# A change to a kernel

A Trainium2 kernel in raw Bass. Each change is traced through the code before it is run; then its result is given, and at the end why.

## The inputs

From the reference program:

~~~python
kernel_name = 'mk_audio_tower_d1_tok_audfeat4096_r4_b67b80'
~~~

The reference program's inputs, by name, type and shape:

~~~text
x: float32 [32, 256, 256]
L0_tok_W_proj: float32 [1024, 1024]
L0_tok_b_proj: float32 [1024]
L0_tok_ln_g: float32 [1024]
L0_tok_ln_b: float32 [1024]
L0_tok_W_wgen: float32 [1024, 40]
L0_tok_b_wgen: float32 [40]
L0_tok_W_ff: float32 [1024, 1024]
L0_tok_b_ff: float32 [1024]
L0_attn_w_qkv: float32 [1536, 1024]
L0_attn_b_qkv: float32 [1536]
L0_attn_w_o: float32 [1024, 512]
L0_attn_b_o: float32 [1024]
L0_ffn_up: float32 [16, 64, 256]
L0_ffn_down: float32 [16, 256, 64]
L0_ffn_perm: int32 [1024]
~~~

## The kernel

This version passes the check below. Parts that the changes do not touch are left out, as marked.

~~~python
import concourse.bass as bass
from concourse import mybir
from contextlib import ExitStack
BATCH, FRAMES, CHANNELS, STRIDE = 32, 256, 256, 4
SEQ = FRAMES // STRIDE
D = CHANNELS * STRIDE
TOKENS = BATCH * SEQ
P = 128
KB = D // P
N = 512
CH = TOKENS // N
TILES = N // P
TAPS, CONV_HEADS = 5, 8
LOGITS = TAPS * CONV_HEADS
PART = 512
HEAD = 64
PAIRS = PART // P
FF_HEADS, FF_IN, FF_MID = 16, 64, 256
# ... lines 19 to 23 left out
UNITS = TILES * CONV_HEADS
LINE = SEQ * UNITS
SEQ_ROWS = SEQ + TAPS - 1
BAND = P * 2192
def audio_tower(nc, x_t, w_proj, w_ff, w_gen, w_qkv_t, w_o_t, up, down, vecs, perm, *outs):
# ... lines 29 to 37 left out
    with ctx:
        base = (nc.sbuf_base + 63) // 64 * 64
        def place(name, shape, dt, at):
            return nc.alloc_sbuf_tensor_at(name, shape, dt, offset=base + at)
        def sem(name):
            return ctx.enter_context(nc.semaphore(name))
        KIB = 1024
        R1, R2, CONST = 0, 64 * KIB, 128 * KIB
        STAGE = CONST + 7 * KIB
        LNT = STAGE + 8 * KIB
        E = LNT + 10 * KIB
        ident = place("ident", [P, P], F32, CONST)
        fold = place("fold", [P, LOGITS], F32, CONST + 1792)
        mean_w = place("mean_w", [P, P], F32, CONST + 512)
        negs = place("negs", [P, SEQ], F32, CONST + 1024)
        vec = place("vec", [P, VECS], F32, CONST + 1536)
        valid = place("valid", [P, TAPS], F32, CONST + 1984)
        eps = place("eps", [P, 1], F32, CONST + 2016)
        rows = place("rows", [P, KB], I32, CONST + 2048)
        masked = place("masked", [P, SEQ], U8, CONST + 2176)
        maskf = place("maskf", [P, SEQ], F32, LNT)
        wg = place("wg", [P, KB, 2, LOGITS], F32R, CONST + 2304)
        smax = place("smax", [P, 2, TILES], F32, CONST + 4992)
        ssum = place("ssum", [P, 2, TILES], F32, CONST + 5056)
        mx5 = place("mx5", [P, UNITS], F32, CONST + 5120)
        su5 = place("su5", [P, UNITS], F32, CONST + 5248)
        lg5 = place("lg5", [P, UNITS, TAPS], F32, CONST + 5376)
        wk5 = place("wk5", [P, TAPS, UNITS], F32, CONST + 6016)
        rstd4 = place("rstd4", [P, TILES], F32, CONST + 6656)
# ... lines 67 to 76 left out
        mean3 = place("mean3", [P, N], F32, LNT + 8 * KIB)
        wp_h = place("wp_h", [P, KB, D], F32R, R1)
        wp_l = place("wp_l", [P, KB, D], F32R, R1 + 32 * KIB)
        xa_h = place("xa_h", [P, KB, N], F32R, E)
        xa_l = place("xa_l", [P, KB, N], F32R, E + 16 * KIB)
        xs = place("xs", [P, KB, N], F32, R2)
        ho = place("ho", [P, KB, N], F32, R2 + 16 * KIB)
        zero = place("zero", [P, BAND // P], F32, R2 + 48 * KIB)
        mean_t = place("mean_t", [P, N], F32, E + 52 * KIB)
        db0 = place("db0", [P, KB, N], F32, R2 + 32 * KIB)
        band0 = place("band0", [P, SEQ, UNITS], F32, R2 + 48 * KIB)
        wf_h = place("wf_h", [P, KB, D], F32R, R2)
        wf_l = place("wf_l", [P, KB, D], F32R, R2 + 32 * KIB)
        db_late = place("db_late", [P, KB, N], F32, R1)
        db_next = place("db_next", [P, KB, N], F32, R1 + 16 * KIB)
        db = [db0, db_next, db_next, db_late]
# ... lines 93 to 98 stand in the diff
        lg = place("lg", [2 * LOGITS, N], F32, E + 40 * KIB)
        mt = place("mt", [P, N], F32, E + 42 * KIB)
        rt = place("rt", [P, N], F32, E + 44 * KIB)
        res = place("res", [P, 2, N], F32, E + 46 * KIB)
        fo = [place(f"fo{i}", [P, N], F32, at)
              for i, at in enumerate((E + 50 * KIB, E + 52 * KIB, LNT + 2 * KIB, LNT + 4 * KIB))]
        sq0 = place("sq0", [P, 2, N], F32, E + 32 * KIB)
        dc = place("dc", [P, KB, N], F32, R1 + 16 * KIB)
        vv = place("vv", [P, TILES, PART], F32, R1)
        wk_h = place("wk_h", [P, KB, PART], F32R, R1 + 32 * KIB)
        wk_l = place("wk_l", [P, KB, PART], F32R, R1 + 48 * KIB)
# ... lines 110 to 116 left out
        xc_h = place("xc_h", [P, KB, N], F32R, E)
        xc_l = place("xc_l", [P, KB, N], F32R, E + 16 * KIB)
        qk = place("qk", [P, 2, N], F32, E + 32 * KIB)
        pr = place("pr", [P, 2, N // 2], F32, E + 40 * KIB)
        pt = place("pt", [P, 2, N // 2], F32, E + 44 * KIB)
        vo = place("vo", [P, N], F32, E + 52 * KIB)
# ... lines 123 to 127 left out
        vs = place("vs", [P, PAIRS, N], F32, E + 16 * KIB)
        vs0 = place("vs0", [P, PAIRS, N], F32, LNT)
        h2 = [place(f"h2_{i}", [P, KB, N], F32, E + 32 * i * KIB) for i in range(2)]
# ... lines 131 to 135 left out
        sq8 = place("sq8", [P, KB, N], F32, E + 16 * KIB)
        dd = place("dd", [P, KB, N], F32, R2 + 48 * KIB)
        mtd = [place(f"mtd{i}", [P, N], F32, at) for i, at in enumerate((E + 48 * KIB, R2 + 8 * KIB))]
        rtd = [place(f"rtd{i}", [P, N], F32, at) for i, at in enumerate((E + 50 * KIB, R2 + 10 * KIB))]
        bank = [ctx.enter_context(nc.psum_tensor(f"bank{i}", [P, N], F32)) for i in range(8)]
        LN_BANK = 6
        const_ld = sem("const_ld")
        masks_ok = sem("masks_ok")
        w_ld = [sem(f"w_ld{i}") for i in range(RAW)]
        ff_used = sem("ff_used")
        w_hi = sem("w_hi")
        w_lo_v = sem("w_lo_v")
        w_lo_g = sem("w_lo_g")
        wg_ok = sem("wg_ok")
        wg_mm, wg_cent, wg_hi, wg_lo = sem("wg_mm"), sem("wg_cent"), sem("wg_hi"), sem("wg_lo")
        zero_ok, band_zeroed = sem("zero_ok"), sem("band_zeroed")
        a_ld = [sem(f"a_ld{k}") for k in range(KB)]
        a_hi, a_lo, a_used, a_mm, a_ev = (sem(s) for s in ("a_hi", "a_lo", "a_used", "a_mm", "a_ev"))
        a_st = [sem(f"a_st{g}") for g in range(2)]
        ln_sum, ln_vac, ln_mean, ln_d, ln_sq, ln_var, ln_std, ln_rstd = (
            sem(s) for s in ("ln_sum", "ln_vac", "ln_mean", "ln_d", "ln_sq", "ln_var", "ln_std", "ln_rstd"))
        st_copied, mean_st, rstd_st, mean3_ok = sem("st_copied"), sem("mean_st"), sem("rstd_st"), sem("mean3_ok")
        b_ld, y_cent = [sem(f"b_ld{n}") for n in range(CH)], sem("y_cent")
        xh_sc, y_scaled, y_b, yr_hi, yr_lo, yr_used, lg_ev, lgt_mm = (
# ... lines 160 to 166 stand in the diff
        fo_st = [sem(f"fo_st{i}") for i in range(4)]
        c_ld, xc_sc, xc_hi, xc_lo, xc_used = (sem(s) for s in ("c_ld", "xc_sc", "xc_hi", "xc_lo", "xc_used"))
        v_mm, v_ev, qk_mm, q_ev, k_ev = (
            sem(s) for s in ("v_mm", "v_ev", "qk_mm", "q_ev", "k_ev"))
        s_mm, s_masked, s_max, s_sub, s_exp, s_sum, s_rec, s_norm = (
            sem(s) for s in ("s_mm", "s_masked", "s_max", "s_sub", "s_exp", "s_sum", "s_rec", "s_norm"))
        pt_mm, pt_ev, pv_mm, vo_ev, vo_st = (
            sem(s) for s in ("pt_mm", "pt_ev", "pv_mm", "vo_ev", "vo_st"))
        vs_ld, vs_hi, vs_lo, vs_used, o_mm, o_ev = (
            sem(s) for s in ("vs_ld", "vs_hi", "vs_lo", "vs_used", "o_mm", "o_ev"))
        o_ld = [[sem(f"o_ld{i}{g}") for g in range(2)] for i in range(2)]
        o_st = [[sem(f"o_st{i}{g}") for g in range(2)] for i in range(2)]
        d_ld, d_cent = [sem(f"d_ld{i}") for i in range(2)], sem("d_cent")
        xd_sc, up_ld = sem("xd_sc"), sem("up_ld")
        g_ld = [[sem(f"g_ld{i}{k}") for k in range(KB)] for i in range(2)]
        d_st = [sem(f"d_st{k}") for k in range(KB)]
        up_mm, gelu_ok, g_used, d_ev, dn_ld = (
            sem(s) for s in ("up_mm", "gelu_ok", "g_used", "d_ev", "dn_ld"))
        def since(e, s, c, per, k):
            if isinstance(c, int):
                if c * per + k > 0:
                    e.wait_ge(s, c * per + k)
            else:
                e.wait_ge(s, c * per + k)
# ... lines 191 to 223 left out
        U_PROJ, U_FF, U_V, U_QK, U_O, U_END = 0, 16, 32, 40, 56, 64
        lo_before = [[sum(1 for u in units[:n] if u[3] == who) for n in range(len(units) + 1)] for who in "vg"]
        def one_seq(x, s):
            return x.rearrange("p (t s q) -> p s t q", s=2, q=SEQ)[:, s]
        def cv_out(n, h, s):
            return bank[cv_banks(n, h)[s]][:, 0:N // 2].rearrange("p (t q) -> p t q", q=SEQ)
# ... lines 230 to 234 left out
        def raw_load(e, u):
# ... lines 236 to 238 left out
            elif dead == KB:
# ... lines 240 to 263 left out
        def unit_hi(act, u):
            unit_landed(act, u)
            st, h, _ = unit_views(u)
            act.activation(h, st, ACT.Copy).then_inc(w_hi, 1)
# ... lines 268 to 283 left out
        def ln_mean_pe(pe, L):
            since(pe, ln_sum, L, 7, 7)
            since(pe, ln_std, L - 1, 1, 1)
            pe.matmul(bank[LN_BANK][:, :], mean_w[:, :], acc[:, :], start=True, stop=True).then_inc(ln_mean, 1)
        def ln_center_dve(v, L, k, src, dst):
            if k == 0:
                since(v, ln_mean, L, 1, 1)
# ... lines 291 to 308 left out
        def ln_var_pe(pe, L):
            since(pe, ln_vac, L, 7, 7)
            since(pe, ln_d, L, 8, 8)
            pe.matmul(bank[LN_BANK][:, :], mean_w[:, :], vacc[:, :], start=True, stop=True).then_inc(ln_var, 1)
# ... lines 313 to 324 left out
        def stat_copy_act(act, L, S):
            since(act, mean_st, S - 1, 16, 16)
            since(act, ln_d, L - 1, 8, 8)
            since(act, ln_mean, L, 1, 1)
            act.activation(mean_t[:, :], bank[LN_BANK][:, :], ACT.Copy).then_inc(st_copied, 1)
        def stat_center(e, L, S, k, src):
# ... lines 331 to 334 left out
            elif L < 3 * CH - 2 and k >= 2:
# ... lines 336 to 342 left out
        def stat_mean_pe(pe, L, b=LN_BANK):
            since(pe, ln_sum, L, 7, 7)
            pe.matmul(bank[b][:, :], mean_w[:, :], acc[:, :], start=True, stop=True).then_inc(ln_mean, 1)
        def stat_var_pe(pe, L, S, b=LN_BANK):
            since(pe, ln_vac, L, 7, 7)
            since(pe, st_copied, S, 1, 1)
            for t in range(TILES):
                if L < CH:
                    tokens = vacc[:, t * P:(t + 1) * P]
                else:
                    tokens = vacc[:, :].rearrange("q (p t) -> q t p", t=TILES)[:, t, :]
                mm = pe.matmul(bank[b][:, t:t + 1], tokens, mean_w[:, 0:1],
                               start=True, stop=True)
            mm.then_inc(ln_var, 1)
        def stat_std_act(act, L, b=LN_BANK):
# ... lines 358 to 361 left out
            act.activation(rstd4[:, :], bank[b][:, 0:TILES], ACT.Sqrt, bias=eps[:, 0:1]).then_inc(ln_std, 1)
# ... lines 363 to 367 left out
        def _(sp):
# ... lines 369 to 380 left out
            for u in range(U_FF, U_FF + 4):
                unit_load(sp, u)
            def a_load(c):
                for k in range(KB):
                    sp.wait_ge(a_lo, (c - 1) * KB + k + 1)
                    sp.dma_start(xs[:, k, :], x_t[k * P:(k + 1) * P, c * N:(c + 1) * N]).then_inc(a_ld[k], 16)
            def stat_store(S, i):
# ... lines 388 to 390 left out
                else:
# ... lines 392 to 395 left out
                    else:
                        sp.dma_start(stat_s[S, 1].rearrange("(p t) -> p t", t=TILES), rstd4[:, :]).then_inc(rstd_st, 16)
# ... lines 398 to 401 left out
            def b_load(n):
                for g in range(2):
                    sp.wait_ge(a_st[g], 16 * (n + 1))
                if n == 1:
                    sp.wait_ge(a_mm, CH * KB)
                elif n == 2:
                    sp.wait_ge(yt_mm, KB * n)
# ... lines 409 to 416 left out
            def band_skew(n):
                sp.wait_ge(sm5, n * 8 + 8)
                sp.wait_ge(band_zeroed, 16 * min(n + 2, CH))
                for s in range(2):
                    for tap in range(TAPS):
                        at = (s * SEQ_ROWS + tap) * LINE
                        dst = band_s[n][at:at + SEQ * (LINE + UNITS)].rearrange("(q n) -> q n", q=SEQ)[:, 0:UNITS]
                        sp.dma_start(dst, wk5[s * SEQ:(s + 1) * SEQ, tap, :]).then_inc(skewed, 16)
            def band_load(n):
                sp.wait_ge(skewed, 160 * (n + 1))
                if n == 0:
                    sp.wait_ge(band_zeroed, 16 * CH)
# ... lines 429 to 435 stand in the diff
                    sp.dma_start(dst[s * SEQ:(s + 1) * SEQ, :, :],
                                 band_s[n][at:at + SEQ * LINE].rearrange("(r n) -> r n", r=SEQ))\
                      .then_inc(band_ld[n % 2], 16)
            for c in range(CH):
                if c + 1 < CH:
                    a_load(c + 1)
                    band_zero(c + 1)
                if c == CH - 1:
                    b_load(0)
                    band_load(0)
# ... lines 446 to 453 left out
            for u in range(U_FF + 4, U_FF + 12):
                unit_load(sp, u)
            for u in range(U_FF + 12, U_V):
                unit_load(sp, u)
            def res_load(c, m):
                if 8 * c + m >= 2:
                    sp.wait_ge(ff_add, 8 * c + m - 1)
                sp.dma_start(res[:, m % 2, :], h0_s[c, :, m * N:(m + 1) * N]).then_inc(res_ld[m % 2], 16)
            def ff_store(c, m):
                sp.wait_ge(ff_add, 8 * c + m + 1)
                sp.dma_start(h1_s[c, :, m * N:(m + 1) * N], fo[m % 4][:, :]).then_inc(fo_st[m % 4], 16)
            def c_load(n):
                if n == 0:
                    sp.wait_ge(yt_mm, KB * (CH - 1))
                else:
                    sp.wait_ge(xc_lo, n * KB)
                for i in range(4):
                    sp.wait_ge(fo_st[i], 16 * 2 * (n + 1))
                sp.dma_start(dc[:, :, :], h1_s[n]).then_inc(c_ld, 16)
            for c in range(CH):
# ... lines 474 to 484 stand in the diff
                            raw_load(sp, u)
                    ff_store(c, m)
                    if m == 5 and c == CH - 2:
                        c_load(0)
                    if m + 2 < KB:
                        res_load(c, m + 2)
            for u in range(U_QK + 4, U_O):
                raw_load(sp, u)
            c_load(1)
            def vs_load(c):
                if c == 0:
                    sp.wait_ge(xc_sc, 8 * CH)
                elif c == 1:
# ... lines 498 to 502 left out
            def h2_load(c):
                if c == 0:
                    sp.wait_ge(qk_mm, 8 * CH)
                elif c == 1:
# ... lines 507 to 573 left out
        def _(g):
            for t, value in ((ident, 0.0), (mean_w, 1.0 / D), (eps, EPS), (valid, 1.0), (maskf, 1.0), (negs, MASKED), (fold, 0.0)):
                g.memset(t[:, :], value).then_inc(masks_ok, 1)
            g.wait_ge(masks_ok, 7)
            g.affine_select(out=ident[:, :], in_=ident[:, :], compare_op=ALU.not_equal, fill=1.0, base=0,
                            pattern=[[-1, P]], channel_multiplier=1).then_inc(masks_ok, 1)
            for s in range(P // SEQ):
                part = slice(s * SEQ, (s + 1) * SEQ)
                g.wait_ge(masks_ok, 8 + 2 * s)
                g.affine_select(out=valid[part, :], in_=valid[part, :], compare_op=ALU.is_ge, fill=0.0,
                                base=1 - TAPS, pattern=[[1, TAPS]], channel_multiplier=1).then_inc(masks_ok, 1)
                g.wait_ge(masks_ok, 9 + 2 * s)
                g.affine_select(out=maskf[part, :], in_=maskf[part, :], compare_op=ALU.is_gt, fill=0.0,
                                base=0, pattern=[[1, SEQ]], channel_multiplier=-1).then_inc(masks_ok, 1)
            g.wait_ge(masks_ok, 12)
            g.tensor_copy(masked[:, :], maskf[:, :]).then_inc(masks_ok, 1)
            for part in range(2):
                g.wait_ge(masks_ok, 13 + part)
                g.affine_select(out=fold[:, :], in_=fold[:, :], compare_op=ALU.not_equal, fill=1.0,
                                base=-part * LOGITS, pattern=[[-1, LOGITS]], channel_multiplier=1).then_inc(masks_ok, 1)
            g.memset(zero[:, :], 0.0).then_inc(zero_ok, 1)
            def a_sum(c, ks):
                for k in ks:
                    since(g, a_ev, c, 8, k + 1)
                    stat_sum_pool(g, c, k, lambda i: ho[:, i, :])
            g.wait_ge(masks_ok, 15)
            for c in range(CH - 1):
# ... lines 601 to 608 stand in the diff
                since(g, res_ld[m % 2], c, 64, 16 * (m // 2 + 1))
                g.tensor_tensor(fo[m % 4][:, :], fo[m % 4][:, :], res[:, m % 2, :], ALU.add).then_inc(ff_add, 1)
            def c_sum(n):
                since(g, c_ld, n, 16, 16)
                ln_sum_pool(g, n + CH, lambda k: dc[:, k, :])
            for m in range(3):
                b_add(0, m)
            for k in range(1, 4):
                ln_var_add(g, CH - 1, k)
            for m in range(3, 6):
                b_add(0, m)
# ... lines 620 to 691 left out
        def _(act):
            act.dma_start(wg_raw[:, :, :], w_gen.rearrange("(k p) n -> p k n", p=P)).then_inc(wg_ok, 16)
            def a_high(c, k):
                since(act, a_ld[k], c, 16, 16)
                released(act, c - 1, k, KB, a_used, a_mm)
                act.activation(xa_h[:, k, :], xs[:, k, :], ACT.Copy).then_inc(a_hi, 1)
            for k in range(KB):
                unit_hi(act, U_PROJ + k)
                a_high(0, k)
            for k in range(KB):
                unit_hi(act, U_PROJ + KB + k)
            def a_evac(c, ms):
                for m in ms:
# ... lines 705 to 708 left out
                    act.wait_ge(a_mm, 8 * c + m + 1)
                    act.activation(ho[:, m, :], bank[m][:, :], ACT.Identity,
                                   bias=vec[:, B_PROJ + m:B_PROJ + m + 1]).then_inc(a_ev, 1)
            def y_high(n, k, src):
                since(act, yr_used, n, 8, k - 1)
                act.activation(yr_h[:, k % 2, :], src[:, k, :], ACT.Copy).then_inc(yr_hi, 1)
            def gate_logits(n):
                since(act, yr_used, n, 8, 8)
                since(act, lgt_mm, n - 1, 1, 1)
                act.activation(lg[:, :], bank[7][0:2 * LOGITS, :], ACT.Copy).then_inc(lg_ev, 1)
            def gate_exp(n):
                since(act, sm5, n, 8, 4)
                act.activation(lg5[:, :, :], lg5[:, :, :], ACT.Exp).then_inc(exp5, 1)
            def turn_evac(n, h):
                since(act, yt_mm, n, 8, h + 1)
                since(act, cv_mm, n, 8, h - 1)
                act.activation(yt[:, h % 2, :], bank[YT_BANKS[h % 2]][:, :], ACT.Copy).then_inc(yt_ev, 1)
            def conv_high(n, h):
                since(act, cv_mm, n, 8, h + 1)
                for s in range(2):
                    act.activation(one_seq(cv_h[:, h, :], s), cv_out(n, h, s), ACT.Copy).then_inc(cv_hi, 1)
# ... lines 730 to 751 left out
            def a_step(c):
                if c > 0:
                    a_stats(c - 1)
                a_evac(c, A_GROUPS[0])
                if c == 0:
                    act.wait_ge(wg_cent, 2)
                    act.activation(wg[:, :, 0, :], wgs[:, :, :], ACT.Copy).then_inc(wg_hi, 1)
                else:
                    gate_logits(c - 1)
                    stat_std_act(act, c - 1)
                    gate_exp(c - 1)
                a_evac(c, A_GROUPS[1])
# ... lines 764 to 788 stand in the diff
                act.wait_ge(ln_d, 8 * (CH - 1) + u - U_FF - 3)
                unit_hi(act, u)
            def c_squares(n, ks=range(KB)):
                for k in ks:
                    ln_square_act(act, n + CH, k, dc[:, k, :])
            def c_std(n):
                if isinstance(n, int) and n == 0:
                    last = lambda e: None
                else:
                    last = lambda e: since(e, xc_sc, n - 1, 8, 8)
                ln_std_act(act, n + CH, last)
            def xc_high(n, k):
                since(act, xc_sc, n, 8, k + 1)
                released(act, n - 1, k, KB, xc_used, qk_mm)
                act.activation(xc_h[:, k, :], dc[:, k, :], ACT.Copy).then_inc(xc_hi, 1)
            def b_step(c, ahead):
                first = c == 0
                if first:
                    act.wait_ge(ln_d, 8 * CH)
                    for k in range(KB):
                        y_base(1, k)
                        unit_hi(act, U_FF + 8 + k)
# ... lines 811 to 818 left out
                    for k in range(KB):
                        y_late(k)
                if not ahead:
                    c_squares(0)
                ff_relu(c, 0)
                ff_relu(c, 1)
                ff_relu(c, 2)
                if c == 1:
                    y_base(2, 0)
                    y_base(2, 1)
# ... lines 829 to 835 stand in the diff
                        xc_high(0, k)
                for m in range(3, 6):
                    ff_relu(c, m)
                if not ahead:
                    for k in range(4):
                        act.wait_ge(ff_used, 4 + k // 2 + 1)
                        unit_hi(act, U_V + k)
                for h in range(CONV_HEADS + 1):
                    if ahead and h < CONV_HEADS:
                        turn_evac(c + 1, h)
                    if h == CONV_HEADS:
                        ff_relu(c, 6)
                    if ahead and h > 0:
                        conv_high(c + 1, h - 1)
# ... lines 850 to 855 stand in the diff
            def c_softmax_exp(c, m):
                for j in range(2):
                    since(act, s_sub, c, 8, 2 * m + j + 1)
                    act.activation(pr[:, j, :], pr[:, j, :], ACT.Exp).then_inc(s_exp, 1)
            def c_qk(c, m):
                since(act, qk_mm, c, 8, 2 * m + 1)
                since(act, s_mm, c, 8, 2 * m)
                act.activation(qk[:, 0, :], bank[0][:, :], ACT.Identity,
                               bias=vec[:, B_Q + m:B_Q + m + 1]).then_inc(q_ev, 1)
            def c_pt(c, m, b=PT_BANK):
                since(act, pt_mm, c, PAIRS, m + 1)
                since(act, pv_mm, c, PAIRS, m)
                act.activation(pt[:, :, :], bank[b][:, :].rearrange("p (j n) -> p j n", j=2), ACT.Copy).then_inc(pt_ev, 1)
            def c_vals(c, m, banks=PV_BANK):
                since(act, pv_mm, c, PAIRS, m + 1)
                since(act, vo_st, c, 64, 16 * m)
                for s in range(2):
                    act.activation(one_seq(vo[:, :], s),
                                   bank[banks[s]][:, 0:N // 2].rearrange("p (t q) -> p t q", q=SEQ), ACT.Identity,
                                   bias=vec[:, B_V + m:B_V + m + 1]).then_inc(vo_ev, 1)
            for u in range(U_V + 4, U_O):
                unit_hi(act, u)
            def c_values(c, ts):
                for t in ts:
                    since(act, v_mm, c, 4, t + 1)
                    since(act, pv_mm, c - 1, PAIRS, PAIRS)
                    act.activation(vv[:, t, :], bank[t][:, :], ACT.Copy).then_inc(v_ev, 1)
            def vs_high(c, ks):
                for k in ks:
# ... lines 885 to 887 left out
                    act.activation(vs_h[:, k, :], src[:, k, :], ACT.Copy).then_inc(vs_hi, 1)
            c_values(0, range(TILES))
            c_qk(0, 0)
            def c_step(c, ahead):
# ... lines 892 to 895 left out
                if later:
                    c_vals(c - 1, PAIRS - 1)
                    c_values(c, range(TILES))
# ... lines 899 to 905 left out
                if not ahead:
                    for u in range(U_O, U_O + 4):
                        unit_hi(act, u)
# ... lines 909 to 920 left out
                if not ahead:
                    for u in range(U_O + 4, U_END):
                        unit_hi(act, u)
# ... lines 924 to 965 left out
        def _(v):
            def a_low(c, k):
                since(v, a_hi, c, 8, k + 1)
                v.tensor_tensor(xa_l[:, k, :], xs[:, k, :], xa_h[:, k, :].bitcast(F32),
                                ALU.subtract).then_inc(a_lo, 1)
# ... lines 971 to 987 left out
            v.wait_ge(masks_ok, 15)
            v.tensor_scalar(out=diagc[0:LOGITS, :], in0=ident[0:LOGITS, 0:LOGITS], scalar1=ccol[0:LOGITS, 0:1],
                            scalar2=None, op0=ALU.mult).then_inc(wg_cent, 1)
            v.wait_ge(wg_hi, 1)
            v.tensor_tensor(wg[:, :, 1, :], wgs[:, :, :], wg[:, :, 0, :].bitcast(F32), ALU.subtract).then_inc(wg_lo, 1)
            v.wait_ge(wg_mm, 2)
            v.tensor_scalar(out=c_bc[:, :], in0=bank[7][:, 128:128 + LOGITS], scalar1=float(D), scalar2=None,
                            op0=ALU.mult).then_inc(wg_lo, 1)
            def y_center(n, k):
                if k == 0:
                    v.wait_ge(b_ld[n], 48)
                v.tensor_tensor(db[n][:, k, :], db[n][:, k, :], mt[:, :], ALU.subtract).then_inc(y_cent, 1)
            def y_scale(n, k):
# ... lines 1001 to 1009 stand in the diff
            def y_low(n, k, src):
                since(v, yr_hi, n, 8, k + 1)
                since(v, yr_used, n, 8, k - 1)
# ... lines 1013 to 1021 stand in the diff
                    v.wait_ge(ln_rstd, n + 1)
                    v.tensor_tensor(tiled, turned, rstd4[:, :].unsqueeze(2).unsqueeze(3)
# ... lines 1024 to 1029 stand in the diff
                                .to_broadcast([P, TILES, CONV_HEADS, TAPS]), ALU.add).then_inc(sm5, 1)
                since(v, sm5, n, 8, 2)
                v.tensor_reduce(mx5[:, :], lg5[:, :, :], AX.X, ALU.max).then_inc(sm5, 1)
                since(v, sm5, n, 8, 3)
                v.tensor_tensor(lg5[:, :, :], lg5[:, :, :], mx5[:, :].unsqueeze(2).to_broadcast(per),
                                ALU.subtract).then_inc(sm5, 1)
                since(v, exp5, n, 1, 1)
                v.tensor_reduce(su5[:, :], lg5[:, :, :], AX.X, ALU.add).then_inc(sm5, 1)
                since(v, sm5, n, 8, 5)
                v.reciprocal(su5[:, :], su5[:, :]).then_inc(sm5, 1)
                turned_wk = wk5[:, :, :].rearrange("p k u -> p u k")
                v.tensor_tensor(turned_wk, lg5[:, :, :], valid[:, :].unsqueeze(1).to_broadcast(per),
                                ALU.mult).then_inc(sm5, 1)
                since(v, sm5, n, 8, 7)
                v.tensor_tensor(turned_wk, turned_wk, su5[:, :].unsqueeze(2).to_broadcast(per),
                                ALU.mult).then_inc(sm5, 1)
            def a_stats(n):
                for k in range(3):
                    y_low(n, k, ho)
                for k in range(KB):
                    stat_center(v, n, n, k, ho[:, k, :])
                    if k + 3 < KB:
                        y_low(n, k + 3, ho)
                stat_recip_dve(v, n)
                gates(n)
            for c in range(CH):
                if c > 0:
                    a_stats(c - 1)
                if c + 1 < CH:
# ... lines 1059 to 1064 stand in the diff
                    ins = v.tensor_tensor(one_seq(cv_l[:, h, :], s), cv_out(n, h, s),
# ... lines 1066 to 1071 stand in the diff
                if c == 0:
                    v.wait_ge(mean3_ok, 1)
                    v.wait_ge(a_mm, 8 * CH)
                    for k in LATE_ORDER:
                        v.tensor_tensor(db_late[:, k, :], ho[:, k, :], mean3[:, :], ALU.subtract).then_inc(ln_d, 1)
                    y_prep(1)
                if c == 1:
                    ln_rstd_dve(v, CH - 1)
                    v.wait_ge(ln_sq, 8 * CH)
                    for k in range(KB):
                        v.tensor_tensor(db_late[:, k, :], db_late[:, k, :], rstd[:, :], ALU.mult).then_inc(xh_sc, 1)
# ... lines 1083 to 1093 stand in the diff
                for k in range(KB):
                    ln_center_dve(v, n + CH, k, dc[:, k, :], dc[:, k, :])
            def c_scale_first():
                ln_rstd_dve(v, CH)
                v.wait_ge(ln_sq, 8 * CH + 8)
                for k in range(KB):
                    v.tensor_tensor(dc[:, k, :], dc[:, k, :], rstd[:, :], ALU.mult).then_inc(xc_sc, 1)
            def xc_low(n, k):
                since(v, xc_hi, n, 8, k + 1)
                since(v, xc_sc, n, 8, k + 1)
                v.tensor_tensor(xc_l[:, k, :], dc[:, k, :], xc_h[:, k, :].bitcast(F32),
# ... lines 1105 to 1110 left out
            def c_softmax_in(c, m):
                for j in range(2):
                    i = 2 * m + j + 1
                    view = bank[4 + j][:, 0:N // 2].rearrange("p (t n) -> p t n", t=TILES)
                    since(v, s_mm, c, 8, i)
                    v.memset(smax[:, j, :], 0.0)
                    v.copy_predicated(view, masked[:, :].unsqueeze(1).to_broadcast([P, TILES, SEQ]),
                                      negs[:, :].unsqueeze(1).to_broadcast([P, TILES, SEQ])).then_inc(s_masked, 1)
# ... lines 1119 to 1122 left out
                    v.tensor_tensor(pr[:, j, :].rearrange("p (t n) -> p t n", t=TILES), view,
                                    smax[:, j, :].unsqueeze(2).to_broadcast([P, TILES, SEQ]),
                                    ALU.subtract).then_inc(s_sub, 1)
            def c_softmax_out(c, m):
                for j in range(2):
                    i = 2 * m + j + 1
                    view = pr[:, j, :].rearrange("p (t n) -> p t n", t=TILES)
# ... lines 1130 to 1134 left out
                    v.tensor_tensor(view, view, ssum[:, j, :].unsqueeze(2).to_broadcast([P, TILES, SEQ]),
# ... lines 1136 to 1247 left out
        def _(pe):
            def a_group(c, g, k):
# ... lines 1250 to 1254 left out
                        since(pe, sm5, c - 1, 8, 1)
                if g == 0:
                    since(pe, a_lo, c, 8, k + 1)
                if isinstance(c, int) and c == 0 and g < 2:
                    wait_units(pe, U_PROJ + KB * g + k + 1)
                for m in ms:
                    cols = slice(m * P, (m + 1) * P)
                    mm = split3(pe, bank[m][:, :], (wp_h[:, k, cols], wp_l[:, k, cols]),
                                (xa_h[:, k, :], xa_l[:, k, :]), k == 0, k == KB - 1)
                    if k == KB - 1:
# ... lines 1265 to 1270 stand in the diff
                for k in range(KB):
                    pe.matmul(bank[7][:, 0:LOGITS], mean_w[:, :], wgs[:, k, :], start=k == 0, stop=k == KB - 1)
                for k in range(KB):
                    mm = pe.matmul(bank[7][0:LOGITS, 64:65], wg_raw[:, k, :], vec[:, LN_B + k:LN_B + k + 1],
                                   start=k == 0, stop=k == KB - 1)
                mm.then_inc(wg_mm, 1)
            def gate_bias():
                pe.wait_ge(wg_cent, 3)
                pe.matmul(bank[7][:, 128:128 + LOGITS], mean_w[0:LOGITS, :], diagc[0:LOGITS, :],
                          start=True, stop=True).then_inc(wg_mm, 1)
            def a_step(c):
                for g in range(3):
                    for k in range(KB):
                        if c == 0 and (g, k) == (2, 0):
# ... lines 1285 to 1291 stand in the diff
                            continue
                        if 0 <= KB * g + k - 2 < KB:
                            gate_block(c - 1, KB * g + k - 2)
# ... lines 1295 to 1303 stand in the diff
                if k == 0 and n < CH - 1:
                    pe.wait_ge(a_ev, 8 * (n + 1))
                if k == 0 and n == CH - 1:
                    pe.wait_ge(ff_ev, 8)
                for whole in (True, False) if k == 0 else (False, True):
                    if whole:
                        mm = pe.matmul(bank[7][0:2 * LOGITS, :], wg[:, k, :, :], yr_h[:, k % 2, :],
                                       start=k == 0, stop=k == KB - 1)
                    else:
                        mm = pe.matmul(bank[7][0:LOGITS, :], wg[:, k, 0, :], yr_l[:, k % 2, :],
                                       start=False, stop=False)
                mm.then_inc(yr_used, 1)
            def gate_turn(n):
                since(pe, lg_ev, n, 1, 1)
                for t in range(TILES):
# ... lines 1319 to 1321 left out
            def turn(n, h):
# ... lines 1323 to 1328 left out
                else:
                    pe.wait_ge(yt_ev, 8 * n + h - 1)
                y = db[n]
                for t in range(TILES):
                    mm = pe.transpose(bank[YT_BANKS[h % 2]][:, t * P:(t + 1) * P], y[:, h, t * P:(t + 1) * P],
                                      ident[:, :])
                mm.then_inc(yt_mm, 1)
            def conv(n, h):
                if n == 0:
                    pe.wait_ge(a_ev, 8 * (CH - 1) + cv_banks(n, h)[1] + 1 + (h == 0))
                    since(pe, cv_lo, n, 8, h - 1)
                elif h == 0:
                    pe.wait_ge(ff_ev, 8 * (n - 1) + CV_BANKS[0][1] + 1)
# ... lines 1342 to 1350 stand in the diff
                        col = t * P + f * SEQ
# ... lines 1352 to 1358 stand in the diff
                if g == 0:
                    since(pe, cv_lo, c, 8, k + 1)
                if isinstance(c, int) and c == 0 and g < 2:
                    wait_units(pe, U_FF + KB * g + k + 1)
                for m in ms:
                    cols = slice(m * P, (m + 1) * P)
                    mm = split3(pe, bank[m][:, :], (wf_h[:, k, cols], wf_l[:, k, cols]),
                                (cv_h[:, k, :], cv_l[:, k, :]), k == 0, k == KB - 1)
                    if k == KB - 1:
                        mm.then_inc(ff_mm, 1)
                if g == 2 and c == CH - 1 and k < KB - 1:
                    mm.then_inc(ff_used, 1)
            def b_step(c, ahead):
                LATE = CH - 1
                for i in range(2 * KB):
                    if c == 0 and i == KB:
                        pe.wait_ge(mean3_ok, 1)
# ... lines 1376 to 1393 left out
                elif ahead:
# ... lines 1395 to 1406 left out
            for h in range(CONV_HEADS):
                if h + 1 < CONV_HEADS:
                    turn(0, h + 1)
                conv(0, h)
                if h == MEAN_AFTER:
                    stat_mean_pe(pe, CH - 1, MEAN_BANK)
# ... lines 1413 to 1415 left out
            def c_values(c, ts, beside=None):
                if c == 0:
                    pe.wait_ge(ff_ev, 8 * (CH - 1) + TILES)
                elif 2 in ts:
# ... lines 1420 to 1424 left out
                for k in range(KB):
# ... lines 1426 to 1428 left out
                    if beside and k == 4:
                        beside()
# ... lines 1431 to 1436 left out
            def c_qk(c, m, beside=None):
# ... lines 1438 to 1442 left out
                elif m == 0:
# ... lines 1444 to 1446 left out
                for k in range(KB):
# ... lines 1448 to 1458 left out
                    if beside and k == 3:
                        beside()
            def c_scores(c, m):
# ... lines 1462 to 1464 left out
                halves = [slice(HEAD * j, HEAD * j + HEAD) for j in range(2)]
                for u in range(TILES // 2):
                    for s in range(2):
                        for i in range(2):
                            at = (2 * u + i) * P + s * SEQ
                            for j in range(2):
                                mm = pe.matmul(bank[4 + j][halves[i], u * P + s * SEQ:u * P + (s + 1) * SEQ],
                                               qk[halves[j], 0, at:at + SEQ], qk[halves[j], 1, at:at + SEQ],
# ... lines 1473 to 1475 left out
            def c_turn(c, m, b=PT_BANK):
                for j in range(2):
# ... lines 1478 to 1482 left out
                    for u in range(TILES // 2):
# ... lines 1484 to 1486 left out
            def c_mix(c, m, banks=PV_BANK):
# ... lines 1488 to 1490 left out
                halves = [slice(HEAD * j, HEAD * j + HEAD) for j in range(2)]
                for t in range(TILES):
                    for j in range(2):
                        col = m * P + j * HEAD
                        for s in range(2):
                            mm = pe.matmul(bank[banks[s]][halves[j], t * SEQ:(t + 1) * SEQ],
                                           vv[halves[s], t, col:col + HEAD], pt[halves[s], j, t * SEQ:(t + 1) * SEQ],
# ... lines 1498 to 1522 left out
            c_values(0, range(TILES))
# ... lines 1524 to 1568 left out
            def ff_up(c, a, blk):
# ... lines 1570 to 1573 left out
                halves = [slice(FF_IN * j, FF_IN * (j + 1)) for j in range(2)]
                for j, r in enumerate(halves):
# ... lines 1576 to 1591 left out
            for s in range(CH * KB):
                c, a = divmod(s, KB)
                if s + 1 < CH * KB:
                    for blk in range(2):
                        ff_up((s + 1) // KB, (s + 1) % KB, blk)
                for i in range(FFB):
                    ff_down(c, a, i)
                for i in range(2):
                    if s == VAR_AT[i]:
                        stat_var_pe(pe, 3 * CH - 2 + i, 2 * CH - 3 + i, FF_VAR_BANK)
                if s == VAR_AT[0]:
# ... lines 1603 to 1609 stand in the diff
SUM_SPLIT = 5
VAR_BANK = 3
# ... lines 1612 to 1617 stand in the diff
def cv_banks(n, h):
    return CV_BANKS[h % 2 if n == 0 else 0]
def kernel(**inputs):
    import numpy as np
    import concourse.bacc as bacc
    from concourse.bass_utils import run_bass_kernel_spmd
    a = {k: np.asarray(v) for k, v in inputs.items()}
    def cols(v):
        return v.reshape(-1, P).T
    arrays = {
        "x_t": a["x"].reshape(TOKENS, D).T,
# ... lines 1629 to 1651 left out
    return np.ascontiguousarray(got).reshape(BATCH, SEQ, D)
~~~

## The check

Each version is built for the chip and then run in the instruction-level simulator with its race detector on. The run must end, and the outputs must be finite and agree with the reference within bounds. A version can fail by a data race, a semaphore race, a deadlock, NaN or inf, wrong values, a read of memory that it has not written, or a refusal by the build. The simulator fills memory that was never written with NaN and refuses most reads of bytes that still belong to an earlier tile.

## Change 1, to the kernel above

~~~diff
--- before.py
+++ after.py
@@ -93,6 +93,7 @@
         cv_h = place("cv_h", [P, KB, N], F32R, R1 + 32 * KIB)
         cv_l = place("cv_l", [P, KB, N], F32R, R1 + 48 * KIB)
         yt = place("yt", [P, 2, N], F32, E)
+        ar = place("ar", [P, 2, N // 2], F32, E + 8 * KIB)
         band = place("band", [P, SEQ, UNITS], F32, E + 16 * KIB)
         yr_h = place("yr_h", [P, 2, N], F32R, E + 32 * KIB)
         yr_l = place("yr_l", [P, 2, N], F32R, E + 36 * KIB)
@@ -160,7 +161,7 @@
             sem(s) for s in ("xh_sc", "y_scaled", "y_b", "yr_hi", "yr_lo", "yr_used", "lg_ev", "lgt_mm"))
         sm5, exp5, skewed = (sem(s) for s in ("sm5", "exp5", "skewed"))
         band_ld = [sem(f"band_ld{n}") for n in range(2)]
-        yt_mm, yt_ev = sem("yt_mm"), sem("yt_ev")
+        yt_mm, yt_ev, ar_ev = sem("yt_mm"), sem("yt_ev"), sem("ar_ev")
         cv_mm, cv_hi, cv_lo, ff_mm, ff_ev, ff_add = (
             sem(s) for s in ("cv_mm", "cv_hi", "cv_lo", "ff_mm", "ff_ev", "ff_add"))
         res_ld = [sem(f"res_ld{i}") for i in range(2)]
@@ -429,7 +430,7 @@
                 elif n == 1:
                     sp.wait_ge(a_mm, CH * KB)
                 else:
-                    sp.wait_ge(cv_mm, n * KB)
+                    sp.wait_ge(ar_ev, n * KB)
                 dst = band0 if n == 0 else band
                 for s in range(2):
                     at = (s * SEQ_ROWS + TAPS - 1) * LINE
@@ -474,11 +475,11 @@
                 if c == 1:
                     b_load(2)
                     band_load(2)
+                res_load(c, 0)
+                res_load(c, 1)
                 if c == 2:
                     band_skew(3)
                     band_load(3)
-                res_load(c, 0)
-                res_load(c, 1)
                 for m in range(KB):
                     if c == CH - 1:
                         for u in {4: range(U_V, U_QK), 6: range(U_QK, U_QK + 2), 7: range(U_QK + 2, U_QK + 4)}.get(m, ()):
@@ -601,8 +602,11 @@
                 a_sum(c, range(1, KB))
                 ln_var_pool(g, c)
             a_sum(CH - 1, range(1, KB))
-            g.wait_ge(cv_mm, 8)
             for u in range(U_FF, U_V):
+                if u < U_FF + 4:
+                    g.wait_ge(yt_mm, 2 * (u - U_FF) + 2)
+                elif u == U_FF + 4:
+                    g.wait_ge(ar_ev, 8)
                 unit_lo(g, u)
             def b_add(c, m):
                 since(g, ff_ev, c, 8, m + 1)
@@ -764,25 +768,24 @@
                 for k in range(KB - 1 if c + 1 < CH else 0):
                     a_high(c + 1, k)
                 if c == CH - 1:
+                    act.wait_ge(a_lo, KB * CH)
                     for k in range(KB):
                         y_base(0, k)
+                        if k % 2 == 0:
+                            unit_hi(act, U_FF + k // 2)
                 a_evac(c, A_GROUPS[2])
                 if c + 1 < CH:
                     a_high(c + 1, KB - 1)
             act.wait_ge(const_ld, 32)
             for c in range(CH):
                 a_step(c)
-            act.wait_ge(a_lo, KB * CH)
-            for u in range(U_FF, U_FF + 4):
-                unit_hi(act, u)
             for h in range(CONV_HEADS + 1):
                 if h < CONV_HEADS:
                     turn_evac(0, h)
                 if h > 0:
                     conv_high(0, h - 1)
-                if h == MEAN_AFTER + 2:
-                    act.wait_ge(ln_mean, CH)
-                    act.activation(mean3[:, :], bank[MEAN_BANK][:, :], ACT.Copy).then_inc(mean3_ok, 1)
+            act.wait_ge(ln_mean, CH)
+            act.activation(mean3[:, :], bank[MEAN_BANK][:, :], ACT.Copy).then_inc(mean3_ok, 1)
             for i in range(2):
                 act.wait_ge(a_st[i], 16 * CH)
             for u in range(U_FF + 4, U_FF + 8):
@@ -829,7 +832,6 @@
                     gate_logits(CH - 1)
                     for k in range(2, KB):
                         y_base(2, k)
-                    gate_exp(CH - 1)
                 if not ahead:
                     c_std(0)
                     for k in range(KB):
@@ -850,6 +852,8 @@
                     if first and h < CONV_HEADS:
                         ln_square_act(act, CH - 1, h, db_late[:, LATE_ORDER[h], :])
                 ff_relu(c, 7)
+                if c == 1:
+                    gate_exp(CH - 1)
             for c in range(CH - 1):
                 b_step(c, True)
             b_step(CH - 1, False)
@@ -1001,9 +1005,11 @@
                 since(v, y_cent, n, 8, k + 1)
                 v.scalar_tensor_tensor(out=db[n][:, k, :], in0=db[n][:, k, :], scalar=vec[:, LN_G + k:LN_G + k + 1],
                                        in1=rt[:, :], op0=ALU.mult, op1=ALU.mult).then_inc(y_scaled, 1)
-            def y_prep(n):
+            def y_prep(n, beside=None):
                 y_center(n, 0)
                 for k in range(KB):
+                    if beside and k == 4:
+                        beside()
                     if k + 1 < KB:
                         y_center(n, k + 1)
                     y_scale(n, k)
@@ -1013,9 +1019,10 @@
                 v.tensor_tensor(yr_l[:, k % 2, :], src[:, k, :], yr_h[:, k % 2, :].bitcast(F32),
                                 ALU.subtract).then_inc(yr_lo, 1)
             def gates(n):
+                gates_copy(n)
+                gates_softmax(n)
+            def gates_copy(n):
                 since(v, lgt_mm, n, 1, 1)
-                since(v, skewed, n - 1, 160, 160)
-                per = [P, UNITS, TAPS]
                 tiled = lg5[:, :, :].rearrange("p (h t) k -> p t h k", t=TILES)
                 turned = bank[7][:, 0:TILES * LOGITS].rearrange("p (t h k) -> p t h k", t=TILES, h=CONV_HEADS)
                 if n < CH - 1:
@@ -1024,6 +1031,10 @@
                                     .to_broadcast([P, TILES, CONV_HEADS, TAPS]), ALU.mult).then_inc(sm5, 1)
                 else:
                     v.tensor_copy(tiled, turned).then_inc(sm5, 1)
+            def gates_softmax(n):
+                since(v, skewed, n - 1, 160, 160)
+                per = [P, UNITS, TAPS]
+                tiled = lg5[:, :, :].rearrange("p (h t) k -> p t h k", t=TILES)
                 since(v, sm5, n, 8, 1)
                 v.wait_ge(wg_lo, 2)
                 v.tensor_tensor(tiled, tiled, c_bc[:, :].rearrange("p (h k) -> p h k", k=TAPS).unsqueeze(1)
@@ -1059,6 +1070,15 @@
                     for k in range(KB):
                         a_low(c + 1, k)
             y_prep(0)
+            def band_turn(n, h):
+                if h == 0:
+                    v.wait_ge(band_ld[n % 2], 32 * (n // 2 + 1))
+                if n == 0 and h == 0:
+                    v.wait_ge(a_mm, 8 * CH)
+                since(v, cv_mm, n, 8, h - 1)
+                b = band0 if n == 0 else band
+                v.tensor_copy(ar[:, h % 2, :].rearrange("p (t q) -> p t q", q=SEQ),
+                              b[:, :, h * TILES:(h + 1) * TILES].rearrange("p q t -> p t q")).then_inc(ar_ev, 1)
             def conv_low(n, h):
                 for s in range(2):
                     v.wait_ge(cv_hi, 16 * n + 2 * h + s + 1)
@@ -1066,6 +1086,8 @@
                                           one_seq(cv_h[:, h, :].bitcast(F32), s), ALU.subtract)
                 ins.then_inc(cv_lo, 1)
             for h in range(CONV_HEADS + 1):
+                if h < CONV_HEADS:
+                    band_turn(0, h)
                 if h > 0:
                     conv_low(0, h - 1)
             def b_step(c):
@@ -1083,11 +1105,14 @@
                         if k > 0:
                             y_low(CH - 1, k - 1, db_late)
                     y_low(CH - 1, KB - 1, db_late)
-                    y_prep(2)
-                    gates(CH - 1)
+                    y_prep(2, lambda: gates_copy(CH - 1))
                 for h in range(CONV_HEADS + 1):
+                    if h < CONV_HEADS:
+                        band_turn(c + 1, h)
                     if h > 0:
                         conv_low(c + 1, h - 1)
+                if c == 1:
+                    gates_softmax(CH - 1)
             for c in range(CH - 1):
                 b_step(c)
             def c_center(n):
@@ -1265,6 +1290,9 @@
                         mm.then_inc(a_mm, 1)
                 if g == 2 and k < KB - 1:
                     mm.then_inc(a_used, 1)
+            pe.wait_ge(masks_ok, 2)
+            for i in range(WARM):
+                pe.matmul(bank[WARM_BANK][:, 0:P], mean_w[:, :], mean_w[:, :], start=True, stop=True)
             def gate_weights():
                 pe.wait_ge(wg_ok, 16 + KB)
                 pe.wait_ge(masks_ok, 15)
@@ -1285,7 +1313,7 @@
                             pe.wait_ge(wg_lo, 2)
                         a_group(c, g, k)
                         if c == 0:
-                            if (g, k) == (1, 0):
+                            if (g, k) == (1, 2):
                                 gate_weights()
                             if (g, k) == (1, 6):
                                 gate_bias()
@@ -1295,9 +1323,9 @@
                         if (g, k) == (0, 2):
                             pe.wait_ge(a_ev, 8 * c)
                             stat_mean_pe(pe, c - 1)
-                        if (g, k) == (1, 3):
+                        if (g, k) == (1, 4):
                             stat_var_pe(pe, c - 1, c - 1)
-                        if (g, k) == (1, 4):
+                        if (g, k) == (1, 5):
                             gate_turn(c - 1)
             def gate_block(n, k):
                 since(pe, yr_lo, n, 8, k + 1)
@@ -1342,9 +1370,7 @@
                 else:
                     pe.wait_ge(cv_lo, 8 * n + h)
                 since(pe, yt_ev, n, 8, h + 1)
-                if h == 0:
-                    pe.wait_ge(band_ld[n % 2], 32 * (n // 2 + 1))
-                b = band0 if n == 0 else band
+                since(pe, ar_ev, n, 8, h + 1)
                 halves = [slice(SEQ * i, SEQ * i + SEQ) for i in range(2)]
                 for t in range(TILES):
                     for f in range(2):
@@ -1352,7 +1378,7 @@
                         for s in range(2):
                             mm = pe.matmul(bank[cv_banks(n, h)[s]][halves[f], t * SEQ:(t + 1) * SEQ],
                                            yt[halves[s], h % 2, col:col + SEQ],
-                                           b[halves[s], :, h * TILES + t], start=True, stop=True)
+                                           ar[halves[s], h % 2, t * SEQ:(t + 1) * SEQ], start=True, stop=True)
                 mm.then_inc(cv_mm, 1)
             def ff_group(c, g, k):
                 ms = A_GROUPS[g]
@@ -1603,7 +1629,7 @@
                     stat_mean_pe(pe, 3 * CH - 1)
 A_GROUPS = [(0, 1, 2), (3, 4, 5), (6, 7)]
 YT_BANKS, CV_BANKS = (0, 2), ((3, 4), (6, 7))
-MEAN_AFTER, MEAN_BANK = 3, 5
+MEAN_AFTER, MEAN_BANK = 7, 5
 LATE_ORDER = (0, 2, 4, 6, 1, 3, 5, 7)
 PT_BANK, PT_LAST = 2, 6
 PV_BANK, PV_LAST = (7, 3), (7, 0)
@@ -1612,6 +1638,7 @@
 CENTERS = ({0: (0, 1), 1: (2, 3), 2: (4, 5), 3: (6, 7)},
            {8: (0, 1), 9: (2, 3), 10: (4, 5), 11: (6, 7)})
 VAR_AT, FF_VAR_BANK = (6, 14), 7
+WARM, WARM_BANK = 12, 7
 RAW = 9
 LOW_FIRST = 6
 PREP_AFTER, GATHER_AFTER = 4, 5
~~~

### Trace

1. The hunks, in order.
- `ar`, `[P, 2, N // 2]` F32, 2 KiB at E+8..E+10 KiB.
- New semaphore `ar_ev`.
- SP `band_load(n)`, n≥2: waits `ar_ev` instead of `cv_mm`, both `n * KB`.
- SP at c==2: two `res_load` calls move before `band_skew(3)`, `band_load(3)`.
- Pool: one `cv_mm` 8 wait becomes `yt_mm` 2, 4, 6, 8, then `ar_ev` 8, ahead of `unit_lo`.
- ACT: `unit_hi(U_FF..U_FF+3)` and the `a_lo` wait move into `a_step(3)`; the `mean3` copy follows the conv loop; `gate_exp(3)` moves to the end of `b_step(1)`.
- DVE: `y_prep` takes a callback at k==4; `gates` splits into `gates_copy` and `gates_softmax`; `band_turn` is new.
- PE: 12 warm matmuls into bank 7; `gate_weights` at (1,2); `stat_var_pe` and `gate_turn` one slot later; `conv` reads `ar`; `MEAN_AFTER` 7.

2. Constants. TOKENS = 2048, so CH = 4; KB = 8, TILES = 4, UNITS = 32, SEQ = 64. `yt` holds E..E+4 KiB, `band` (64·32·4 = 8 KiB) E+16..E+24, `yr_h` starts at E+32. So `ar` is clear of those. It lies on slice 4 of `xa_h` (E+8) and later of `xc_h`.

3. Can the first `ar` write hit live `xa_h`? `band_turn(0, 0)` has `v.wait_ge(a_mm, 8 * CH)`, 32, the last projection group's final count; the last PE read of `xa_h` is then done. At the other end, `xc_high` writes slice 4 in ACT's last `b_step`, after `conv_high(3, 7)` waited `cv_mm` 32. The last `ar` read is behind it.

4. Slots of `ar`. The wait `since(v, cv_mm, n, 8, h - 1)` gives, for n=0: h=0 and 1 nothing, h=2 needs 1 (conv 0 finished, slot 0), h=7 needs 6 (conv 5, slot 1). For n=1, h=0 needs 7, meaning conv(0,6), the previous slot 0 reader. For n=3, h=7 needs 30, conv(3,5). Each matches the slot. The reader has `since(pe, ar_ev, n, 8, h + 1)`: 1 at first, 32 at last. RAW and WAR both closed.

5. Shape and values. The copy writes `(t q)` from `b[:, :, h*TILES:(h+1)*TILES]` turned to `p t q`. So `ar[.., t*64+q]` equals `b[.., q, h*4+t]`, exactly the old operand. Both matmul inputs remain F32 in `halves[s]`; `tensor_copy` is SBUF to SBUF on VectorE.

6. Could DVE and PE block each other in this pipeline? For n>0, conv(n,h) waits `cv_lo` 8n+h, issued by DVE after `band_turn(n,h)`. Of PE, `band_turn(n,h)` needs conv(n,h-2) (at h=0 and 1 conv(n-1,6) and conv(n-1,7), or for n=0 `a_mm` 32), and at h=0 it also needs the band load; `conv_low(n,h-1)` needs only conv(n,h-1) and ACT. For n=0 conv waits one count less. No cycle.

7. Band reloads. `band_load(2)` waits `ar_ev` 16, which is `band_turn(1,7)`; `band_load(3)` waits 24. PE no longer reads the band, so the copies are the only readers. `band_ld[n % 2]` waits are 32, 32, 64, 64 with two DMAs of 16 each: full counts, as the Trainium skill's DMA page demands, since intermediate values say nothing about which bytes landed.

8. Pool's shorter waits. `wf_l` at R2+32 KiB has 4 KiB per k. Row k covers `db0` slices 2k and 2k+1 for k<4. The wait for u=U_FF+k is `yt_mm` 2k+2: both transposes finished even if the unit covers the whole row. Rows 4 and 5 cover `band0`; `ar_ev` 8 means all eight `band_turn(0, h)` copies read it. `zero` reaches 8768 bytes from R2+48 KiB into row 6; `band_load(0)` waited `band_zeroed` for all chunks, and `ar_ev` follows it. Later units only follow these waits.

9. Early `unit_hi`. `wf_h` rows 0..3 lie on `xs` (R2..R2+16 KiB). `act.wait_ge(a_lo, KB * CH)` precedes the first, and `a_lo` 32 follows `a_hi` 32, so both readers of `xs` are finished. Does ACT stall there? DVE issues `a_low(3, k)` in its c==2 trip, before `y_prep(0)`, which feeds `y_base(0, k)`. The order of `w_hi` counts is unchanged. `ho` starts at R2+16 KiB, past row 3.

10. The split gates. `gates_copy(n)` writes `lg5` ahead of the `skewed` wait. Is an old `lg5` read open? The last reader is the multiply by `valid`, which raises `sm5` to 8n+7; DVE itself waits that count before its next multiply. Skew DMAs read `wk5`, not `lg5`, and `gates_softmax` keeps `since(v, skewed, n - 1, 160, 160)` before writing `wk5`. Closed.

11. The callback at k==4. By then `y_scale(2, 0..3)` has issued. ACT needs `y_base(2, 0)` and `(2, 1)`, then runs `gate_logits(3)` before `y_base(2, 2)`, so `lgt_mm` can arrive. PE's exact place for `gate_turn(3)` and bank 7's later guard are left out; nothing printed closes a cycle.

12. `gates_softmax(3)` raises `sm5` to 26, 27, 28; `gate_exp(3)` waits 28 and raises `exp5` to 4; DVE goes on to 32. ACT reaches it after `ff_relu(1, 7)`, which needs conv(2,·) but not band 3. SP's moved `res_load(2, ·)` waits `ff_add` 15 and 16, but `ff_store(1, 7)` had already waited 16. Then `band_skew(3)` waits `sm5` 32 and `band_turn(3, 0)` the load. The chain runs forward only.

13. `mean3`. `stat_mean_pe` now follows conv(0,7); bank 5 was evacuated since conv(0,0) waited `a_ev` 24+4+1+1 = 30. ACT waits `ln_mean` 4 before the copy; PE waits `mean3_ok` at i==KB before group 1 uses bank 5, and DVE waits it too. Intact.

14. Warm matmuls. `masks_ok` 2 must mean `ident` and `mean_w`. Both are the first Pool memsets; could a third memset's count stand in? The Trainium skill's GPSIMD page says each core starts the next instruction only after its share of the last, and completion needs all eight cores, so completions follow order here. `mean_w` is fully written by its memset. Bank 7 is next written by PE itself in `gate_weights` with `start` on the first k; the PSUM page states matmuls complete in program order. No engine reads the warm output.

15. `gate_weights` at (1,2) still precedes `gate_bias` at (1,6). PE now needs units U_PROJ+10 and +11 first; DVE's order of those lows against its `wg_mm` wait is left out, so this stays unsettled. `stat_var_pe` at (1,4) and `gate_turn` at (1,5) still precede group 2 on banks 6 and 7, and gate blocks end at (1,1).

16. Weighing. No printed line yields a fault. The riskiest new access is `ar` over `xa_h` and its two slots, closed by `a_mm` 32 and `since(v, cv_mm, n, 8, h - 1)`. The residual doubt is a deadlock through the unprinted order around `gate_weights` or `gate_turn(3)`. The forecast is a pass.

Verdict before the run: it passes the check (chance of passing: 77 in 100).

### Result

The version passed the check. It also gave the right result on a Trainium2 chip.

## Why change 1 passed

A near version failed with a data race:

~~~text
RaceCondition: Single-core race (core 0)
WRITE(ar_95) without proper synchronization with prior op READ(xa_h_80) which is PE instruction #854, but this WRITE is only synchronized with PE instructions through #806.
Prior Instruction I-6319 :  PE Matmult out=[dt.float32@bank7_set:[[512, 128], [1, 512]]] in=[dt.float32r@xa_h_80_set+2048:[[4096, 128], [1, 512]], dt.float32r@wp_l_79_set+4992:[[8192, 128], [1, 128]]] start_tensor_calc=False stop_tensor_calc=False tile_size=(128, 128) tile_position=(0, 0)  update:S[a_used]++1
[cut]
~~~

From that version to this one:

~~~diff
--- before.py
+++ after.py
@@ -1074,4 +1074,6 @@
                 if h == 0:
                     v.wait_ge(band_ld[n % 2], 32 * (n // 2 + 1))
+                if n == 0 and h == 0:
+                    v.wait_ge(a_mm, 8 * CH)
                 since(v, cv_mm, n, 8, h - 1)
                 b = band0 if n == 0 else band
~~~

The easiest place to break is the first write of `ar`. `ar` is 2 KiB at `E + 8 * KIB`, exactly slice 4 of `xa_h`, since each `[P, N]` F32 slice takes 2 KiB. DVE reaches `band_turn(0, 0)` while PE may still multiply chunk 3. There `band_ld[0]` at 32 only says that band 0 has landed, and `since(v, cv_mm, n, 8, h - 1)` waits for nothing at h=0. The line that orders PE's reads is `v.wait_ge(a_mm, 8 * CH)`: `a_mm` reaches 32 only at the last k=7 matmul of the last group, and the PSUM page says that matmuls complete in program order.

The near version lacks only that condition and its wait. Its message names WRITE(`ar_95`) against a READ of `xa_h` at `+2048`, which is 4·512 and so slice 4. `bank7`, `wp_l` at `+4992` (4·1024 + 7·128) and `a_used` make it group 2, k=4, m=7. The write was ordered with PE only through #806, and the read is #854. The rule comes from the message and the code: a new tile that another engine writes over old bytes must be ordered behind the last read of those bytes.

The trace in hindsight. The forecast was right. Step 3 decided it: it asked whether the first `ar` write meets a live `xa_h` and closed that with `a_mm` 32, the wait whose removal the near run shows to race. Step 4 closes the later slot reuse with counts that recompute.

Step 6 is false in "For n>0, conv(n,h) waits `cv_lo` 8n+h": at h=0 the branch `elif h == 0:` waits `ff_ev`, 8(n-1)+5. The absence of a cycle still stands.

Steps 11 and 15 rested partly on left-out lines, the placing of `gate_turn(3)` and the lows before `wg_mm`; the pass settles both deadlock doubts. Step 15 also names its units one too high: the argument `U_PROJ + KB * g + k + 1` is a count, one past the unit that the row needs, and goes from 9 at (1,0) to 11 at (1,2), so the added units are U_PROJ+9 and +10. The chip run also gave the right result.

To carry over. When a change places a new buffer over bytes of an older operand and gives the write to another engine, find the wait that covers the older operand's last read; a wait for the new buffer's own input need not cover it, and a slot wait that is empty on the first trip does not.
